# A change to a kernel

A Trainium2 kernel in raw Bass. Each change is traced through the code before it is run; then its result is given, and at the end why.

## The inputs

From the reference program:

~~~python
kernel_name = 'mk_decoder_preln_d1_seqx_r8_3be545'
~~~

The reference program's inputs, by name, type and shape:

~~~text
x: float32 [4, 256, 256]
itok_BxS_13_99985: int32 [4, 256]
ctx_2048: float32 [4, 256, 256]
L0_attn_W_attn: float32 [256, 768]
L0_attn_W_proj: float32 [256, 256]
L0_attn_lambda_q1: float32 [256]
L0_attn_lambda_k1: float32 [256]
L0_attn_lambda_q2: float32 [256]
L0_attn_lambda_k2: float32 [256]
L0_ffn_router_w: float32 [256, 8]
L0_ffn_w1: float32 [8, 256, 1024]
L0_ffn_w2: float32 [8, 512, 256]
L0_ffn_w_gate: float32 [256, 1024]
L0_ffn_w_up: float32 [256, 1024]
L0_ffn_w_down: float32 [1024, 256]
~~~

## The kernel

This version passes the check below. Parts that the changes do not touch are left out, as marked.

~~~python
from contextlib import ExitStack
import numpy as np
import concourse.bass as bass
from concourse import mybir
F32 = mybir.dt.float32
F32R = mybir.dt.float32r
BF16 = mybir.dt.bfloat16
I32 = mybir.dt.int32
U32 = mybir.dt.uint32
ALU = mybir.AluOpType
ACT = mybir.ActivationFunctionType
AXX = mybir.AxisListType.X
P = 128
B, S, D = 4, 256, 256
T = B * S
TT = T // P
TB = S // P
HALF = T // 2
TH = HALF // P
KD = D // P
H = 16
HD = D // H
HP = 32
Q4 = 4
NQ = H // Q4
LAMBDA_INIT = 0.2
SCALE = float(HD // 2) ** -0.5
EPS = 1e-5
Q_PARTS = (0, 0, 1, 0, 2, 1)
K_PARTS = (0, 1, 0, 2, 0, 1)
NT = len(Q_PARTS)
PIECES = (((0, S), (S, HALF)), ((HALF, T),))
KS_ROWS = NT * HD
KA_ROWS = KS_ROWS + 3
XE = 4
VOCAB = 12500
PER_X = VOCAB // XE
E = 8
INTER = 512
SHARED = 1024
NM = (T * 2 + E * (P - 1)) // P
MAGIC = float(0x5F3759DF)
HEADS_IN_SLOT = (2, 2, 1, 1, 2, 1, 1, 1)
HEADS_AT_END = (3, 2)
SBUF_FROM, SBUF_TO = 16512, 229344
HIGH_LAG, LOW_LAG = 2, 3
WARM_UP = 3
def decoder_layer(nc, x, ids, ctxT, w_qk, w_v, w_proj, lam_vecs, router_w, w1, w2, w_gate, w_up, w_down,
                  ident_c, coef_c, iota_c, before_c, tiles_c, out):
    with ExitStack() as ctx:
        places, free = {}, [SBUF_FROM]
        def sb(name, shape, dt=F32, over=None):
            if over is None:
                places[name] = free[0]
                free[0] += -(-int(np.prod(shape[1:])) * mybir.dt.size(dt) // 32) * 32
                assert free[0] <= SBUF_TO
            else:
                places[name] = places[over[0]] + 4 * over[1]
            return nc.alloc_sbuf_tensor_at(name, shape, dt, offset=places[name], align_bytes=32)
        def sem(name):
            return ctx.enter_context(nc.semaphore(name))
        xs = sb("xs", [P, TT, D])
        hn = sb("hn", [P, TT, D])
        hT = sb("hT", [P, KD, T])
# ... lines 65 to 67 left out
        pre = sb("pre", [P, 6144])
# ... lines 69 to 74 left out
        wsg = pre[:, 0:4096].rearrange("p (o k f) -> p o k f", o=2, k=KD)
# ... lines 76 to 99 left out
        ct = sb("ct", [P, XE, KD, D])
        moe = sb("moe", [P, 3584])
        xmask = moe[:, 0:2048].bitcast(BF16).rearrange("p (e t) -> p e t", e=XE)
        xt = moe[:, 0:512].rearrange("p (s d) -> p s d", s=2)
        xtT = moe[:, 512:1024].rearrange("p (s t) -> p s t", s=2)
        ma = moe[:, 1024:2048].rearrange("p (s f) -> p s f", s=2)
        maT = moe[:, 2048:3072].rearrange("p (s f) -> p s f", s=2)
        ysb = moe[:, 3072:3584].rearrange("p (s d) -> p s d", s=2)
        idb = moe[:, 2048:3072].bitcast(I32)
        hTh = sb("hTh", [P, KD, T], F32R, over=("hT", 0))
        hTl = sb("hTl", [P, KD, T], F32R, over=("early", 0))
        cth = sb("cth", [P, XE, KD, D], F32R, over=("mid", 0))
        ctl = sb("ctl", [P, XE, KD, D], F32R, over=("mid", 2048))
        aTh = sb("aTh", [P, XE * KD, HALF], F32R, over=("big", W2O))
        aTl = sb("aTl", [P, XE * KD, HALF], F32R, over=("big", W2O + 4096))
        am = ct[:, :, :, :].rearrange("p e k d -> p (e k d)").rearrange("p (s t) -> p s t", s=4)
        zrow = sb("zrow", [P, D])
        before = sb("before", [P, P])
        beforeb = sb("beforeb", [P, P], BF16)
        onesb = sb("onesb", [P, P], BF16)
        tiles = sb("tiles", [1, NM, E - 1])
        tge = sb("tge", [1, NM, E - 1])
        eidf = sb("eidf", [1, NM])
        eid = sb("eid", [1, NM], I32)
        chosen = sb("chosen", [P, TT, E], BF16)
        cnt = sb("cnt", [P, 6, E])
        posf = sb("posf", [P, TT, E])
        posm = sb("posm", [P, 2, TT, E])
        posr = sb("posr", [P, 2, TT])
        pos = sb("pos", [P, 2 * TT], U32)
        aT = mid[:, 0:4096].rearrange("p (f t) -> p f t", f=8)
        sg = mid[:, 4096:5120].rearrange("p (s t) -> p s t", s=2)
        pm = mid[:, 5120:6144].rearrange("p (s t) -> p s t", s=2)
        msg = pm
        rw = sb("rw", [P, KD, E])
        iota = sb("iota", [P, E])
        lg = sb("lg", [P, TT, E])
        mx8 = sb("mx8", [P, TT, 8])
        ix8 = sb("ix8", [P, TT, 8], U32)
        ixf = sb("ixf", [P, TT, 2])
        oh = sb("oh", [P, 2, TT, E])
        gw = sb("gw", [P, 4, TT])
        w1v = big[:, 0:W2O].rearrange("p (e k f) -> p e k f", e=E, k=KD)
        w2v = big[:, W2O:W2O + E * W2S].rearrange("p (e k n) -> p e k n", e=E, k=INTER // P)
        gat = big[:, 0:2 * TT * D].rearrange("p (r t d) -> p r t d", r=2, t=TT)
        ps_s = [ctx.enter_context(nc.psum_tensor(f"ps_s{i}", [P, 512], F32)) for i in range(2)]
        ps_t = [ctx.enter_context(nc.psum_tensor(f"ps_t{i}", [P, 1024], F32)) for i in range(2)]
        ps_o = ctx.enter_context(nc.psum_tensor("ps_o", [P, 512], F32))
        ps_m = ctx.enter_context(nc.psum_tensor("ps_m", [P, 512], F32))
        FIRST_S = (ps_s[0], ps_s[1], ps_o)
        qk_dram = nc.dram_tensor("qk_parts", (2, 3, KD, P, T), BF16, kind="Internal").ap()
        xp_dram = nc.dram_tensor("routed_rows", (NM * P, D), F32, kind="Internal").ap()
        yp_dram = nc.dram_tensor("routed_out", (NM * P, D), F32, kind="Internal").ap()
        mx_dram = nc.dram_tensor("mx_parts", (3, TB, H, P), BF16, kind="Internal").ap()
# ... lines 154 to 161 left out
        ld_rw = sem("ld_rw")
# ... lines 163 to 170 left out
        hT_sb = sem("hT_sb")
# ... lines 172 to 199 left out
        pool_step = sem("pool_step")
        xp_ps = sem("xp_ps")
        xp_sg = sem("xp_sg")
        xp_pm = sem("xp_pm")
        xa_ok = sem("xa_ok")
        xh_ok = sem("xh_ok")
        xl_ok = sem("xl_ok")
        hl_ok = sem("hl_ok")
        cs_ok = sem("cs_ok")
        xy_ps = sem("xy_ps")
        x2_ok = sem("x2_ok")
        lg_ps = sem("lg_ps")
        lg_sb = sem("lg_sb")
        gd_ok = sem("gd_ok")
        ge_ok = sem("ge_ok")
        ch_ok = sem("ch_ok")
        rk_ps = sem("rk_ps")
        pos_ok = sem("pos_ok")
        eid_ok = sem("eid_ok")
        lt_ok = sem("lt_ok")
        ld_lt = sem("ld_lt")
        ld_ws = sem("ld_ws")
        ld_we = sem("ld_we")
        zr_ok = sem("zr_ok")
# ... lines 224 to 227 left out
        ga_ok = sem("ga_ok")
        gy_ps = sem("gy_ps")
# ... lines 230 to 247 left out
        FS, FB = SHARED // P, INTER // P
        block = ctx.enter_context(nc.Block())
        class Steps:
            def __init__(self, eng, s):
                self.eng, self.s, self.n, self.off = eng, s, 0, None
            def done(self, ins):
                self.n += 1
                ins.then_inc(self.s, 1)
            def wait(self):
                self.eng.wait_ge(self.s, self.n if self.off is None else self.off + self.n)
        @block.sync
        def _(sp):
# ... lines 260 to 267 left out
            sp.dma_start(idb, ids.partition_broadcast(P)).then_inc(ld_ids, 16)
            sp.dma_start(rw[:], router_w.rearrange("(k p) e -> p k e", p=P)).then_inc(ld_rw, 16)
            for hf in range(2):
                tok = slice(hf * HALF, (hf + 1) * HALF)
                for w in range(2):
                    sp.wait_ge(qk_h, 4 * hf + 2 * w + 2)
                    sp.wait_ge(qk_l, 4 * hf + 2 * w + 2)
                    for j in range(3):
                        sp.dma_start(qk_dram[w, j, :, :, tok].rearrange("b p t -> p b t"),
                                     parts[:, w, j, :, tok]).then_inc(qk_out[w], 16)
                for piece, (t0, t1) in enumerate(PIECES[hf]):
                    for dst, w, of in ((qst, 0, Q_PARTS), (kst, 1, K_PARTS)):
# ... lines 280 to 284 left out
            def aug(b):
                sp.wait_ge(nm_ready, b + 1)
                sp.dma_start(mx_dram.rearrange("j t h n -> (t h) j n"), nmp[:, :, :]).then_inc(aug_out, 16)
                sp.wait_ge(aug_out, 16 * b + 16)
                for tt in range(TB):
                    sp.dma_start(qst[KS_ROWS:KA_ROWS, :, bass.ds(b * S + tt * P, P)],
                                 mx_dram[:, tt, :, :]).then_inc(aug_in, 16)
            for b in range(B):
                if b > 0:
                    sp.wait_ge(aug_in, 32 * b)
                aug(b)
                if b == 1:
                    sp.dma_start(ct[:], ctxT).then_inc(ld_ct, 16)
                    sp.wait_ge(zr_ok, 1)
                    sp.dma_start(xp_dram.rearrange("(n p) d -> p n d", p=P),
# ... lines 300 to 302 left out
            for o, w in enumerate((w_gate, w_up)):
                sp.dma_start(wsg[:, o, :, :], w.rearrange("(k p) f -> p k f", p=P)).then_inc(ld_ws, 16)
            sp.dma_start(wsd, w_down.rearrange("(k p) n -> p k n", p=P)).then_inc(ld_ws, 16)
            for e in range(E):
                sp.dma_start(w1v[:, e, :, :], w1[e].rearrange("(k p) f -> p k f", p=P)).then_inc(ld_we, 16)
# ... lines 308 to 310 left out
            def load_rows(i, par):
                sp.wait_ge(xT_ps, i + 1)
                sp.dma_start(xt[:, par, :], xp_dram[bass.ds(i * P, P), :]).then_inc(ld_xt[par], 16)
# ... lines 314 to 323 left out
        def _(pool):
# ... lines 325 to 339 left out
            for e in range(1, XE):
# ... lines 341 to 346 left out
                pool.wait_ge(pool_step, steps)
                pool.tensor_tensor(xmask[:, e - 1, :], xge[:, a, :], xge[:, c, :], ALU.subtract).then_inc(pool_step, 1)
                steps += 1
                pool.wait_ge(pool_step, steps)
                if e == XE - 1:
                    pool.tensor_copy(xmask[:, e, :], xge[:, c, :]).then_inc(mask_ok, 1)
            def vcopy(b, src):
                pool.wait_ge(pv_done, 8 * b + 2)
                pool.tensor_copy(vaug[:, :, :, 0:HD], src).then_inc(vaug_ok, 1)
            pool.wait_ge(v_sb, 4)
            pool.wait_ge(s_const, 2)
            vcopy(0, vall[:, 0:TB, :, :])
            pool.wait_ge(ld_ct, 16)
            pool.wait_ge(qk_out[0], 96)
            pool.wait_ge(qk_out[1], 96)
            pool.tensor_copy(cth[:, :, :, :], ct[:]).then_inc(cs_ok, 1)
            pool.wait_ge(cs_ok, 1)
            pool.tensor_tensor(ctl[:, :, :, :], ct[:], cth[:, :, :, :].bitcast(F32), ALU.subtract).then_inc(cs_ok, 1)
            with pool.Fori(1, B) as b:
                vcopy(b, vall[:, bass.ds(b * TB, TB), :, :])
            pool.wait_ge(mask_ok, 1)
            pool.wait_ge(cs_ok, 2)
            for n in range(2 * XE * KD):
                hf, e, fb = n // 8, (n % 8) // 2, n % 2
                pool.wait_ge(xp_pm, n + 1)
                if n >= 4:
                    pool.wait_ge(xh_ok, n - 3)
                    pool.wait_ge(xl_ok, n - 3)
                pool.tensor_tensor(am[:, n % 4, :], pm[:, n % 2, :], xmask[:, e, hf * HALF:(hf + 1) * HALF],
                                   ALU.mult).then_inc(xa_ok, 1)
            pool.wait_ge(pos_ok, 1)
            pool.wait_ge(zr_out, 16)
            for t in range(TT):
                for r in range(2):
                    pool.indirect_dma_start(out=xp_dram[:, :],
                                            out_offset=bass.IndirectOffsetOnAxis(ap=pos[:, r * TT + t:r * TT + t + 1], axis=0),
                                            in_=hn[:, t, :], in_offset=None).then_inc(scat, 16)
            def store_rows(i, par):
                pool.wait_ge(my_sb, i + 3)
                pool.dma_start(yp_dram[bass.ds(i * P, P), :], ysb[:, par, :]).then_inc(y_out[par], 16)
# ... lines 387 to 398 left out
        def _(act):
            act.dma_start(ident[:], ident_c).then_inc(ld_ident, 16)
            act.dma_start(wqk[:], w_qk).then_inc(ld_wqk, 16)
            act.dma_start(wv[:], w_v).then_inc(ld_wv, 16)
            act.sem_inc(p_ready, 2)
            act.sem_inc(o_evac, 1)
            act.wait_ge(lam_dot, 2)
            act.activation(lam[:, 2:4], lam[:, 0:2], ACT.Exp).then_inc(lam_exp, 1)
            def evac_hT(stage, hf, banks):
                for k in range(KD):
                    n = 4 * stage + 2 * hf + k + 1
                    act.wait_ge(hT_ps, n)
                    act.activation((hTh if stage == 1 else hT)[:, k, hf * HALF:(hf + 1) * HALF], banks[k],
                                   ACT.Copy).then_inc(hT_sb, 1)
            for hf in range(2):
                evac_hT(0, hf, (ps_s[0][:], ps_s[1][:]))
                if hf == 0:
                    act.wait_ge(coef_ok, 1)
                for n in range(4 * hf, 4 * hf + 4):
                    w, blk = (n % 4) // 2, n % 2
                    bank = ps_t[(n % 4) // 2][:, (n % 2) * 512:(n % 2 + 1) * 512]
                    act.wait_ge(qk_ps, n + 1)
                    if n >= 2:
                        act.wait_ge(qk_t, n - 1)
                    sc = coef[:, 0:1] if w == 0 else 1.0
                    act.activation(fq[:, n % 2, :], bank, ACT.Copy, scale=sc).then_inc(qk_f, 1)
                    act.activation(parts[:, w, 0, blk, hf * HALF:(hf + 1) * HALF], bank, ACT.Copy, scale=sc).then_inc(qk_h, 1)
                for i, bank in enumerate((ps_o, ps_m)):
                    t = hf * TH + 2 * i
                    act.wait_ge(v_ps, 2 * hf + i + 1)
                    act.activation(vall[:, t:t + 2, :, :], bank[:].rearrange("p (t h d) -> p t h d", t=2, h=H),
                                   ACT.Copy).then_inc(v_sb, 1)
            def weights(b, i):
                act.wait_ge(t_ready, 8 * b + i + 1)
                act.wait_ge(pv_done, 8 * b + i + 1)
                act.activation(pt[:, i % 2, :], ps_t[i % 2][:], ACT.Exp).then_inc(p_ready, 1)
            def batch(b, following):
                for i in range(2, 8):
                    weights(b, i)
                    if i % 2 == 0 or i == 7:
                        q = i // 2 - 1 if i < 7 else NQ - 1
                        act.wait_ge(pv_done, 8 * b + 2 * q + 4)
                        act.wait_ge(ot_ready, 4 * b + q + 1)
                        act.activation(osb[:, q, :], ps_o[:, 0:S], ACT.Copy).then_inc(o_evac, 1)
                for i in range(2):
                    following(i)
                act.wait_ge(bt_ready, b + 2)
                act.activation(onT.rearrange("p t k n -> p (t k n)"), ps_m[:], ACT.Copy).then_inc(onT_ok, 1)
            for i in range(2):
                weights(0, i)
            with act.Fori(0, B - 1) as b:
                batch(b, lambda i: weights(b + 1, i))
            def hidden_silu(n):
                act.wait_ge(xp_ps, n + 1)
                if n >= 2:
                    act.wait_ge(xp_pm, n - 1)
                act.activation(sg[:, n % 2, :], ps_t[(n % 4) // 2][:, (n % 2) * 512:(n % 2 + 1) * 512],
                               ACT.Silu).then_inc(xp_sg, 1)
            evac_hT(1, 0, (ps_s[0][:], ps_s[1][:]))
            batch(B - 1, hidden_silu)
            LB = (ps_o[:], ps_m[:])
            def hidden_high(n):
                act.wait_ge(xa_ok, n + 1)
                if n == 0:
                    act.wait_ge(pv_done, 8 * B + 2)
                if n == 8:
                    act.wait_ge(xy_ps, TH)
                act.activation(aTh[:, n % 8, :], am[:, n % 4, :], ACT.Copy).then_inc(xh_ok, 1)
            for hf in range(2):
                for n in range(8 * hf, 8 * hf + 8 + HIGH_LAG):
                    if 2 <= n < 8 * hf + 8:
                        hidden_silu(n)
                    if n >= 8 * hf + HIGH_LAG:
                        hidden_high(n - HIGH_LAG)
                evac_hT(1 + hf, 1 - hf, LB)
            def shared_act(hf, fs):
                for f in fs:
                    m = FS * hf + f
                    act.wait_ge(gu_ps, m + 1)
                    if m >= 2:
                        act.wait_ge(ga_ok, m - 1)
                    act.activation(sg[:, m % 2, :], ps_t[m % 2][:, 0:512], ACT.Silu).then_inc(gu_sg, 1)
            def tile_in(i, par):
                act.wait_ge(xT_ps, i + 3)
                act.wait_ge(mu_ps, i + 1)
                act.activation(xtT[:, par, :], ps_o[:, 0:D], ACT.Copy).then_inc(xT_sb, 1)
            def tile_silu(i, par):
                act.wait_ge(mg_ps, i + 1)
                act.wait_ge(ma_ok, i + 1)
                act.activation(msg[:, par, :], ps_t[par][:, 0:INTER], ACT.Silu).then_inc(m_sg, 1)
            def tile_turn(i, par):
                act.wait_ge(at_ps, i + 3)
                act.wait_ge(my_ps, i + 1)
                act.activation(maT[:, par, :], ps_m[:], ACT.Copy).then_inc(at_sb, 1)
            shared_act(0, range(0, 2))
            evac_hT(2, 1, LB)
            shared_act(0, range(2, 4))
            act.wait_ge(gd_ok, 1)
            act.activation(gw[:, 1, :], gw[:, 0, :], ACT.Exp).then_inc(ge_ok, 1)
            shared_act(0, range(4, FS))
            tile_in(0, 0)
            tile_silu(0, 0)
            with act.Fori(0, NM // 2) as j:
                for par in range(2):
                    i = 2 * j + par
                    tile_in(i + 1, 1 - par)
                    tile_turn(i, par)
                    tile_silu(i + 1, 1 - par)
            tile_turn(NM - 1, 0)
            shared_act(1, range(FS))
        @block.vector
        def _(dve):
            mine = Steps(dve, dve_step)
            dve.sem_inc(s_used, 2)
            def layernorm(t0, t1, arrived=lambda t: None):
                for t in range(t0, t1):
                    arrived(t)
                    mine.done(dve.bn_stats(st6[:, t, :], xs[:, t, :]))
                mine.wait()
                for t in range(t0, t1):
                    mine.done(dve.bn_aggr(mv[:, t, :], st6[:, t, :]))
                mine.wait()
                ts = slice(t0, t1)
                var, half, y, a, c = (nw[:, i, ts] for i in range(5))
                mine.done(dve.tensor_scalar(var, mv[:, ts, 1], EPS, None, ALU.add))
                mine.wait()
                mine.done(dve.tensor_scalar(half.bitcast(I32), var.bitcast(I32), 1, None, ALU.logical_shift_right))
                mine.wait()
                mine.done(dve.tensor_scalar(y.bitcast(I32), half.bitcast(I32), -1.0, MAGIC, ALU.mult, ALU.add))
                mine.wait()
                for _ in range(3):
                    mine.done(dve.tensor_tensor(a, y, y, ALU.mult))
                    mine.wait()
                    mine.done(dve.scalar_tensor_tensor(out=c, in0=a, scalar=-0.5, in1=var, op0=ALU.mult, op1=ALU.mult))
                    mine.wait()
                    mine.done(dve.scalar_tensor_tensor(out=y, in0=c, scalar=1.5, in1=y, op0=ALU.add, op1=ALU.mult))
                    mine.wait()
                for t in range(t0, t1):
                    dve.tensor_scalar(hn[:, t, :], xs[:, t, :], mv[:, t, 0:1], nw[:, 2, t:t + 1],
                                      ALU.subtract, ALU.mult).then_inc(h_ready, 1)
            layernorm(0, TH, lambda t: dve.wait_ge(ld_x[0], 16))
            dve.wait_ge(ld_c, 48)
# ... lines 541 to 550 left out
            for hf in range(2):
                for n in range(4 * hf, 4 * hf + 4):
# ... lines 553 to 555 left out
                    dve.wait_ge(qk_h, n + 1)
                    dve.tensor_tensor(tq[:, n % 2, :], fq[:, n % 2, :], high, ALU.subtract).then_inc(qk_t, 1)
                    dve.wait_ge(qk_t, n + 1)
                    mine.done(dve.tensor_copy(middle, tq[:, n % 2, :]))
                    mine.wait()
                    dve.tensor_tensor(low, tq[:, n % 2, :], middle, ALU.subtract).then_inc(qk_l, 1)
            def score_max(n, h, bank):
                dve.wait_ge(s_ready, n + 1)
                dve.tensor_reduce(rmax[:, :, h:h + 1], bank[:].rearrange("p (t s) -> p t s", t=TB),
                                  AXX, ALU.max).then_inc(s_used, 1)
            def minus_max(b):
                dve.wait_ge(rm_T, b + 1)
                if not (isinstance(b, int) and b == 0):
                    dve.wait_ge(aug_out, 16 * b)
                dve.tensor_scalar(nmf[:, 0, :], ps_m[0:2 * H, 0:P], -1.0, None, ALU.mult).then_inc(nm_read, 1)
                dve.wait_ge(nm_read, b + 1)
                mine.done(dve.tensor_copy(nmp[:, 0, :], nmf[:, 0, :]))
# ... lines 573 to 576 left out
                mine.wait()
                dve.tensor_tensor(nmp[:, 2, :], nmf[:, 1, :], nmp[:, 1, :], ALU.subtract).then_inc(nm_ready, 1)
            def normalise(b, q):
                dve.wait_ge(ot_ready, 4 * b + q + 5)
                quad = ps_m[:, 0:TB * P].rearrange("p (t j c) -> p t j c", t=TB, j=Q4)
                mine.done(dve.reciprocal(rcp[:], quad[:, :, :, HD]))
                mine.wait()
                if q == 0:
                    dve.wait_ge(bt_ready, b + 1)
                dve.tensor_tensor(onn[:, :, Q4 * q:Q4 * (q + 1), :], quad[:, :, :, 0:HD],
                                  rcp[:].unsqueeze(3).broadcast_to([P, TB, Q4, HD]), ALU.mult).then_inc(on_ready, 1)
            dve.sem_inc(x1_ok, 1)
            for b in range(2):
# ... lines 590 to 592 left out
                minus_max(b)
            def add_attention(b, tok):
                dve.wait_ge(pr_ready, b + 1)
                dve.scalar_tensor_tensor(out=tok, in0=ps_m[:], scalar=1.0 - LAMBDA_INIT, in1=tok,
                                         op0=ALU.mult, op1=ALU.add).then_inc(x1_ok, 1)
            def batch(b, more, tok):
                heads = iter(range(H))
                def maxima(n):
                    if more:
                        for _ in range(n):
                            h = next(heads)
                            score_max(H * b + 2 * H + h, h, ps_s[h % 2])
# ... lines 605 to 615 left out
            def rows_of(b):
                return xflat[:, bass.ds(b * (TB * D), TB * D)]
# ... lines 618 to 624 left out
            layernorm(0, TH, lambda t: dve.wait_ge(x1_ok, 3))
            def low_hT(stage, hf, banks):
                for k in range(KD):
                    dve.wait_ge(hT_sb, 4 * stage + 2 * hf + k + 1)
                    tok = slice(hf * HALF, (hf + 1) * HALF)
                    dve.tensor_tensor(hTl[:, k, tok], banks[k], hTh[:, k, tok].bitcast(F32), ALU.subtract).then_inc(hl_ok, 1)
            def hidden(n):
                dve.wait_ge(xp_sg, n + 1)
                if n >= 2:
                    dve.wait_ge(xa_ok, n - 1)
                dve.tensor_tensor(pm[:, n % 2, :], ps_t[(n % 4) // 2][:, (n % 2) * 512:(n % 2 + 1) * 512],
                                  sg[:, n % 2, :], ALU.mult).then_inc(xp_pm, 1)
            def hidden_low(n):
                dve.wait_ge(xh_ok, n + 1)
                dve.tensor_tensor(aTl[:, n % 8, :], am[:, n % 4, :], aTh[:, n % 8, :].bitcast(F32),
                                  ALU.subtract).then_inc(xl_ok, 1)
            def add_experts(t):
                dve.wait_ge(xy_ps, t + 1)
                dve.tensor_tensor(xs[:, t, :], ps_s[t % 2][:, 0:D], xs[:, t, :], ALU.add).then_inc(x2_ok, 1)
# ... lines 644 to 668 left out
                if n >= 8 + LOW_LAG:
                    hidden_low(n - LOW_LAG)
            dve.wait_ge(x2_ok, TH)
            layernorm(0, 2)
            for t in range(TH, TH + 2):
                add_experts(t)
            layernorm(2, TH)
            for t in range(TH + 2, TT):
                add_experts(t)
            dve.wait_ge(x2_ok, TT)
            layernorm(TH, TT)
            def shared_mult(hf, fs):
                for f in fs:
                    m = FS * hf + f
                    dve.wait_ge(gu_sg, m + 1)
                    if hf == 1:
                        dve.wait_ge(gy_ps, TH)
                    dve.tensor_tensor(aT[:, f, :], ps_t[m % 2][:, 512:1024], sg[:, m % 2, :], ALU.mult).then_inc(ga_ok, 1)
            shared_mult(0, range(0, 2))
            dve.wait_ge(lg_ps, 1)
            mine.done(dve.tensor_copy(lg[:], ps_o[:, 0:TT * E].rearrange("p (t e) -> p t e", t=TT)))
            mine.wait()
            for t in range(TT):
                mine.done(dve.max(mx8[:, t, :], lg[:, t, :]))
            mine.wait()
            for t in range(TT):
                mine.done(dve.max_index(ix8[:, t, :], mx8[:, t, :], lg[:, t, :]))
            dve.tensor_tensor(gw[:, 0, :], mx8[:, :, 1], mx8[:, :, 0], ALU.subtract).then_inc(gd_ok, 1)
            mine.wait()
            mine.done(dve.tensor_copy(ixf[:], ix8[:, :, 0:2]))
# ... lines 699 to 704 left out
            def shared_add(hf):
                for t in range(hf * TH, hf * TH + TH):
                    dve.wait_ge(gy_ps, t + 1)
                    dve.tensor_tensor(xs[:, t, :], ps_s[t % 2][:, 0:D], xs[:, t, :], ALU.add).then_inc(gy_ok, 1)
# ... lines 709 to 735 left out
            dve.tensor_copy(pos[:], posr[:].rearrange("p r t -> p (r t)")).then_inc(pos_ok, 1)
            dve.wait_ge(ge_ok, 1)
            mine.done(dve.tensor_scalar(gw[:, 2, :], gw[:, 1, :], 1.0, None, ALU.add))
            mine.wait()
            mine.done(dve.reciprocal(gw[:, 3, :], gw[:, 2, :]))
            mine.wait()
            mine.done(dve.tensor_tensor(gw[:, 0, :], gw[:, 3, :], gw[:, 1, :], ALU.mult))
            shared_mult(0, range(4, FS))
            shared_add(0)
            dve.sem_inc(ma_ok, 2)
            dve.sem_inc(my_sb, 2)
            def tile_mult(i, par):
                dve.wait_ge(m_sg, i + 1)
                dve.wait_ge(mu_ps, i + 3)
                dve.wait_ge(at_ps, i + 1)
                dve.tensor_tensor(ma[:, par, :], ps_t[par][:, 512:1024], msg[:, par, :], ALU.mult).then_inc(ma_ok, 1)
            def tile_out(i, par, stored):
                dve.wait_ge(my_ps, i + 3)
                if stored is not None:
                    dve.wait_ge(y_out[par], stored)
                dve.tensor_copy(ysb[:, par, :], ps_s[par][:, 0:D]).then_inc(my_sb, 1)
            tile_mult(0, 0)
            tile_mult(1, 1)
            tile_out(0, 0, None)
            tile_mult(2, 0)
            tile_out(1, 1, None)
            with dve.Fori(1, NM // 2) as j:
                for par in range(2):
                    i = 2 * j + par
                    tile_mult(i + 1, 1 - par)
                    tile_out(i, par, 16 * j)
            tile_out(NM - 1, 0, 16 * (NM // 2))
            shared_mult(1, range(FS))
            for hf in range(2):
                dve.wait_ge(gath[hf], 32 * TH)
                for t in range(hf * TH, hf * TH + TH):
                    dve.wait_ge(gy_ok, TH)
                    for r, w in ((0, 3), (1, 0)):
                        ins = dve.scalar_tensor_tensor(out=xs[:, t, :], in0=gat[:, r, t, :], scalar=gw[:, w, t:t + 1],
                                                       in1=xs[:, t, :], op0=ALU.mult, op1=ALU.add)
                        if r == 0:
                            mine.done(ins)
                            mine.wait()
                    if hf == 0:
                        ins.then_inc(fin_ok, 1)
                    else:
                        mine.done(ins)
                        mine.wait()
# ... lines 784 to 786 left out
        @block.tensor
        def _(pe):
            def transposes(stage, hf, banks):
                for k in range(KD):
                    pe.wait_ge(h_ready, 8 * stage + TH * (hf + 1))
                    n = 4 * stage + 2 * hf + k
                    if n >= 2:
                        pe.wait_ge(hT_sb, n - 1)
                    if n >= 6:
                        pe.wait_ge(hl_ok, min(n - 5, 4))
                    for t in range(TH):
                        last = pe.transpose(banks[k][:, t * P:(t + 1) * P], hn[:, hf * TH + t, k * P:(k + 1) * P], ident[:])
                    last.then_inc(hT_ps, 1)
            pe.sem_inc(pv_done, 2)
            pe.sem_inc(xT_ps, 2)
            pe.sem_inc(mu_ps, 2)
            pe.sem_inc(my_ps, 2)
            pe.sem_inc(at_ps, 2)
            pe.wait_ge(ld_ident, 16)
            for _ in range(WARM_UP):
                pe.matmul(ps_t[0][:, 0:512], ident[:], ident[:].unsqueeze(1).broadcast_to([P, 4, P]), start=True, stop=True)
            pe.wait_ge(ld_wqk, 16)
            for hf in range(2):
                tok = slice(hf * HALF, (hf + 1) * HALF)
                transposes(0, hf, ps_s)
                pe.wait_ge(hT_sb, 2 * hf + 2)
                for n in range(4 * hf, 4 * hf + 4):
                    if hf == 1:
# ... lines 815 to 822 left out
                for i, bank in enumerate((ps_o, ps_m)):
# ... lines 824 to 830 left out
                    last.then_inc(v_ps, 1)
            def scores(bank, h, rows, keys):
                for tt in range(TB):
                    last = pe.matmul(bank[:, tt * S:(tt + 1) * S], rows(h, tt), keys(h), start=True, stop=True)
                last.then_inc(s_ready, 1)
            def rows_of(b):
                return (lambda h, tt: qst[0:KS_ROWS, h, bass.ds(b * S + tt * P, P)],
                        lambda h: kst[0:KS_ROWS, h, bass.ds(b * S, S)])
            def max_rows(b):
                pe.wait_ge(s_used, H * b + H + 2)
                pe.transpose(ps_m[0:2 * H, 0:P], rmax[:, :, :].rearrange("p t h -> p (t h)"), ident[:]).then_inc(rm_T, 1)
            def exps_in(b, i):
                q, st = i // 2, i % 2
                if i == 0:
                    pe.wait_ge(aug_in, 32 * b + 32)
                pe.wait_ge(p_ready, 8 * b + i + 1)
                for j in range(Q4):
                    h = Q4 * q + j
                    last = pe.matmul(ps_t[i % 2][:, j * S:(j + 1) * S], kst[0:KA_ROWS, h, bass.ds(b * S + st * P, P)],
                                     qst[0:KA_ROWS, h, bass.ds(b * S, S)], start=True, stop=True)
                last.then_inc(t_ready, 1)
            def batch(b, more, following, fill=lambda n: None):
# ... lines 853 to 855 left out
                def maxima(n):
                    if more:
                        for _ in range(n):
                            h = next(heads)
                            pe.wait_ge(s_used, H * b + 2 * H + h + 1)
                            scores(ps_s[h % 2], h, rows, keys)
                def values(i):
                    q, st = i // 2, i % 2
                    pe.wait_ge(p_ready, 8 * b + i + 3)
                    if st == 0:
                        pe.wait_ge(o_evac, 4 * b + q + 1)
                    for j in range(Q4):
                        h = Q4 * q + j
                        last = pe.matmul(ps_o[HP * j:HP * (j + 1), 0:S], vaug[:, st, h, :], pt[:, i % 2, j * S:(j + 1) * S],
                                         start=(st == 0), stop=(st == TB - 1))
                    last.then_inc(pv_done, 1)
                def turn_quad(q):
                    pe.wait_ge(o_evac, 4 * b + q + 2)
                    if q == 0:
                        pe.wait_ge(x1_ok, b + 1)
                        pe.wait_ge(nm_read, b + 2 if more else B)
                    else:
                        pe.wait_ge(on_ready, 4 * b + q)
                    for tt in range(TB):
                        last = pe.transpose(ps_m[:, tt * P:(tt + 1) * P], osb[:, q, tt * P:(tt + 1) * P], ident[:])
                    last.then_inc(ot_ready, 1)
# ... lines 882 to 919 left out
            for b in range(2):
                pe.wait_ge(qk_in[b], 192)
                rows, keys = rows_of(b)
                for h in range(H):
                    n = H * b + h
                    if n >= len(FIRST_S):
                        pe.wait_ge(s_used, n + 3 - len(FIRST_S))
                    scores(FIRST_S[n % len(FIRST_S)], h, rows, keys)
                if b == 1:
# ... lines 929 to 941 left out
            def experts_up(n):
                hf, e, fb = n // 8, (n % 8) // 2, n % 2
                if n == 0:
                    pe.wait_ge(cs_ok, 2)
                    pe.wait_ge(hl_ok, 2)
                    pe.wait_ge(p_ready, 8 * B + 2)
                if n >= 4:
                    pe.wait_ge(xp_pm, n - 3)
                if n == 8:
                    pe.wait_ge(hl_ok, 4)
                bank = ps_t[(n % 4) // 2][:, (n % 2) * 512:(n % 2 + 1) * 512]
                w, tok = slice(fb * P, (fb + 1) * P), slice(hf * HALF, (hf + 1) * HALF)
# ... lines 954 to 958 left out
            for hf in range(2):
                for n in range((4, 8)[hf], 8 * hf + 8):
                    experts_up(n)
                for ts in ((0, 1), (2,), (3,)):
                    for i in range(XE * KD):
                        if ts[0] == 0:
                            pe.wait_ge(xl_ok, 8 * hf + i + 1)
                        for t in ts:
                            if i == 0 and hf * TH + t >= 2:
                                pe.wait_ge(x2_ok, hf * TH + t - 1)
                            rows = slice(t * P, (t + 1) * P)
                            for j, (u, v) in enumerate(((aTh, cth), (aTh, ctl), (aTl, cth))):
                                last = pe.matmul(ps_s[t % 2][:, 0:D], u[:, i, rows], v[:, i // 2, i % 2, :],
                                                 start=(i == 0 and j == 0), stop=(i == XE * KD - 1 and j == 2))
                            if i == XE * KD - 1:
                                last.then_inc(xy_ps, 1)
                    if hf == 0 and ts[0] == 0:
                        transposes(1, 1, (ps_o, ps_m))
            transposes(2, 0, (ps_o, ps_m))
            def shared_up(hf, fs):
                tok = slice(hf * HALF, (hf + 1) * HALF)
                for f in fs:
                    m = FS * hf + f
                    if m >= 2:
                        pe.wait_ge(ga_ok, m - 1)
                    for o in range(2):
                        for k in range(KD):
                            last = pe.matmul(ps_t[m % 2][:, o * 512:(o + 1) * 512], wsg[:, o, k, f * P:(f + 1) * P],
                                             hT[:, k, tok], start=(k == 0), stop=(k == KD - 1))
                    last.then_inc(gu_ps, 1)
            def shared_down(hf):
                pe.wait_ge(ga_ok, FS * (hf + 1))
                for t in range(TH):
                    tt = hf * TH + t
                    if t >= 2:
                        pe.wait_ge((gy_ok, fin_ok)[hf], tt - 1)
                    for f in range(FS):
                        last = pe.matmul(ps_s[tt % 2][:, 0:D], aT[:, f, t * P:(t + 1) * P], wsd[:, f, :],
                                         start=(f == 0), stop=(f == FS - 1))
                    last.then_inc(gy_ps, 1)
            pe.wait_ge(xp_pm, 16)
            pe.wait_ge(ld_ws, 48)
            pe.wait_ge(hT_sb, 10)
            shared_up(0, range(0, 2))
            transposes(2, 1, (ps_o, ps_m))
            pe.wait_ge(ld_rw, 16)
            pe.wait_ge(hT_sb, 12)
            for tt in range(TT):
                for k in range(KD):
                    last = pe.matmul(ps_o[:, tt * E:(tt + 1) * E], hT[:, k, tt * P:(tt + 1) * P], rw[:, k, :],
                                     start=(k == 0), stop=(k == KD - 1))
            last.then_inc(lg_ps, 1)
            shared_up(0, range(2, 4))
            pe.wait_ge(ch_ok, 1)
            pe.wait_ge(lt_ok, 2)
            pe.matmul(ps_m[:, 0:TT * E], beforeb[:], chosen[:].rearrange("p t e -> p (t e)"), start=True, stop=False,
                      skip_group_check=True)
            for t in range(TT - 1):
                later = TT - 1 - t
                pe.matmul(ps_m[:, (t + 1) * E:TT * E], onesb[:], chosen[:, t:t + 1, :].broadcast_to([P, later, E]),
                          start=False, stop=False, skip_group_check=True)
            for t in range(TT):
                last = pe.matmul(ps_m[:, TT * E:TT * E + E], onesb[:], chosen[:, t, :], start=False, stop=(t == TT - 1),
                                 skip_group_check=True)
            last.then_inc(rk_ps, 1)
            shared_up(0, range(4, FS))
            shared_down(0)
            def expert_of(i):
                return pe.value_load(eid[0:1, bass.ds(i, 1)], min_val=0, max_val=E - 1)
            def turn_rows(i, par, loads):
                pe.wait_ge(ld_xt[par], loads)
                pe.wait_ge(xT_sb, i) if not isinstance(i, int) or i > 0 else None
                for k in range(KD):
                    last = pe.transpose(ps_o[:, k * P:(k + 1) * P], xt[:, par, k * P:(k + 1) * P], ident[:])
                last.then_inc(xT_ps, 1)
            def up(i, par):
                e = expert_of(i)
                pe.wait_ge(xT_sb, i + 1)
                pe.wait_ge(ma_ok, i + 1)
                for o, done in ((0, mg_ps), (1, mu_ps)):
                    for k in range(KD):
                        last = pe.matmul(ps_t[par][:, o * 512:(o + 1) * 512], xtT[:, par, k * P:(k + 1) * P],
                                         big[:, bass.ds(e * W1S + (2 * k + o) * INTER, INTER)],
                                         start=(k == 0), stop=(k == KD - 1))
                    last.then_inc(done, 1)
            def turn_hidden(i, par):
                pe.wait_ge(ma_ok, i + 3)
                pe.wait_ge(at_sb, i) if not isinstance(i, int) or i > 0 else None
                for f in range(FB):
                    last = pe.transpose(ps_m[:, f * P:(f + 1) * P], ma[:, par, f * P:(f + 1) * P], ident[:])
                last.then_inc(at_ps, 1)
            def down(i, par):
                e = expert_of(i)
                pe.wait_ge(at_sb, i + 1)
                pe.wait_ge(my_sb, i + 1)
                for f in range(FB):
                    last = pe.matmul(ps_s[par][:, 0:D], maT[:, par, f * P:(f + 1) * P],
                                     big[:, bass.ds(e * W2S + W2O + f * D, D)], start=(f == 0), stop=(f == FB - 1))
                last.then_inc(my_ps, 1)
            pe.wait_ge(eid_ok, 1)
            pe.wait_ge(ld_we, 16 * 2 * E)
            pe.wait_ge(gy_ok, TH)
            turn_rows(0, 0, 16)
            up(0, 0)
            with pe.Fori(0, NM // 2) as j:
                for par in range(2):
                    i = 2 * j + par
                    turn_rows(i + 1, 1 - par, 16 * j + 16 * (par + 1))
                    turn_hidden(i, par)
                    up(i + 1, 1 - par)
                    down(i, par)
            turn_hidden(NM - 1, 0)
            down(NM - 1, 0)
            pe.wait_ge(ma_ok, NM + 2)
            pe.wait_ge(my_sb, NM + 2)
            shared_up(1, range(FS))
            shared_down(1)
def _consts():
    p = np.arange(P)
    ident = np.eye(P, dtype=np.float32)
    first = (p % HD) < HD // 2
    coef = np.stack([np.where(first, SCALE, 0.0), np.where(first, 0.0, -SCALE)], axis=1).astype(np.float32)
    iota = np.tile(np.arange(E, dtype=np.float32), (P, 1))
    before = (p[:, None] < p[None, :]).astype(np.float32)
    tiles = np.repeat(np.arange(NM, dtype=np.float32)[:, None], E - 1, axis=1)[None]
    return {"ident": ident, "coef": coef, "iota": iota, "before": before, "tiles": tiles}
def kernel(x, itok_BxS_13_99985, ctx_2048, L0_attn_W_attn, L0_attn_W_proj, L0_attn_lambda_q1, L0_attn_lambda_k1,
# ... lines 1086 to 1089 left out
    C = D // 2
# ... lines 1091 to 1110 left out
    for name, a in arrays.items():
        a = np.ascontiguousarray(a)
        feeds[f"in_{name}"] = a
        args.append(nc.dram_tensor(f"in_{name}", a.shape, mybir.dt.from_np(a.dtype), kind="ExternalInput").ap())
    args.append(nc.dram_tensor("out_0", (B, S, D), F32, kind="ExternalOutput").ap())
# ... lines 1116 to 1119 left out
~~~

## The check

Each version is built for the chip and then run in the instruction-level simulator with its race detector on. The run must end, and the outputs must be finite and agree with the reference within bounds. A version can fail by a data race, a semaphore race, a deadlock, NaN or inf, wrong values, a read of memory that it has not written, or a refusal by the build. The simulator fills memory that was never written with NaN and refuses most reads of bytes that still belong to an earlier tile.

## Change 1, to the kernel above

~~~diff
--- before.py
+++ after.py
@@ -112,6 +112,12 @@
         ctl = sb("ctl", [P, XE, KD, D], F32R, over=("mid", 2048))
         aTh = sb("aTh", [P, XE * KD, HALF], F32R, over=("big", W2O))
         aTl = sb("aTl", [P, XE * KD, HALF], F32R, over=("big", W2O + 4096))
+        rw = sb("rw", [P, KD, E])
+        rwh = sb("rwh", [P, KD, E], F32R)
+        rwl = sb("rwl", [P, KD, E], F32R)
+        wsh = [sb("wsh_a", [P, 2, KD, INTER], F32R, over=("moe", 1536)),
+               sb("wsh_b", [P, 2, KD, INTER], F32R, over=("ct", 0))]
+        wsl = sb("wsl", [P, 2, KD, SHARED], F32R, over=("pre", 0))
         am = ct[:, :, :, :].rearrange("p e k d -> p (e k d)").rearrange("p (s t) -> p s t", s=4)
         zrow = sb("zrow", [P, D])
         before = sb("before", [P, P])
@@ -131,7 +137,6 @@
         sg = mid[:, 4096:5120].rearrange("p (s t) -> p s t", s=2)
         pm = mid[:, 5120:6144].rearrange("p (s t) -> p s t", s=2)
         msg = pm
-        rw = sb("rw", [P, KD, E])
         iota = sb("iota", [P, E])
         lg = sb("lg", [P, TT, E])
         mx8 = sb("mx8", [P, TT, 8])
@@ -206,6 +211,9 @@
         xl_ok = sem("xl_ok")
         hl_ok = sem("hl_ok")
         cs_ok = sem("cs_ok")
+        rs_ok = sem("rs_ok")
+        wh_ok = sem("wh_ok")
+        wl_ok = sem("wl_ok")
         xy_ps = sem("xy_ps")
         x2_ok = sem("x2_ok")
         lg_ps = sem("lg_ps")
@@ -362,6 +370,10 @@
             pool.tensor_copy(cth[:, :, :, :], ct[:]).then_inc(cs_ok, 1)
             pool.wait_ge(cs_ok, 1)
             pool.tensor_tensor(ctl[:, :, :, :], ct[:], cth[:, :, :, :].bitcast(F32), ALU.subtract).then_inc(cs_ok, 1)
+            pool.wait_ge(ld_rw, 16)
+            pool.tensor_copy(rwh[:], rw[:]).then_inc(rs_ok, 1)
+            pool.wait_ge(rs_ok, 1)
+            pool.tensor_tensor(rwl[:], rw[:], rwh[:].bitcast(F32), ALU.subtract).then_inc(rs_ok, 1)
             with pool.Fori(1, B) as b:
                 vcopy(b, vall[:, bass.ds(b * TB, TB), :, :])
             pool.wait_ge(mask_ok, 1)
@@ -374,6 +386,13 @@
                     pool.wait_ge(xl_ok, n - 3)
                 pool.tensor_tensor(am[:, n % 4, :], pm[:, n % 2, :], xmask[:, e, hf * HALF:(hf + 1) * HALF],
                                    ALU.mult).then_inc(xa_ok, 1)
+            for i in range(2):
+                pool.wait_ge(wh_ok, i + 1)
+                fs = slice(i * INTER, (i + 1) * INTER)
+                pool.tensor_tensor(wsl[:, :, :, fs].rearrange("p o k f -> p (o k) f"),
+                                   wsg[:, :, :, fs].rearrange("p o k f -> p (o k) f"),
+                                   wsh[i][:, :, :, :].bitcast(F32).rearrange("p o k f -> p (o k) f"),
+                                   ALU.subtract).then_inc(wl_ok, 1)
             pool.wait_ge(pos_ok, 1)
             pool.wait_ge(zr_out, 16)
             for t in range(TT):
@@ -408,7 +427,7 @@
                 for k in range(KD):
                     n = 4 * stage + 2 * hf + k + 1
                     act.wait_ge(hT_ps, n)
-                    act.activation((hTh if stage == 1 else hT)[:, k, hf * HALF:(hf + 1) * HALF], banks[k],
+                    act.activation((hT if stage == 0 else hTh)[:, k, hf * HALF:(hf + 1) * HALF], banks[k],
                                    ACT.Copy).then_inc(hT_sb, 1)
             for hf in range(2):
                 evac_hT(0, hf, (ps_s[0][:], ps_s[1][:]))
@@ -470,7 +489,15 @@
                         hidden_silu(n)
                     if n >= 8 * hf + HIGH_LAG:
                         hidden_high(n - HIGH_LAG)
-                evac_hT(1 + hf, 1 - hf, LB)
+                if hf == 0:
+                    evac_hT(1, 1, LB)
+            act.wait_ge(ld_ws, 48)
+            for i, left in enumerate((xa_ok, xl_ok)):
+                act.wait_ge(left, 2 * XE * KD)
+                act.activation(wsh[i][:, :, :, :].rearrange("p o k f -> p (o k) f"),
+                               wsg[:, :, :, i * INTER:(i + 1) * INTER].rearrange("p o k f -> p (o k) f"),
+                               ACT.Copy).then_inc(wh_ok, 1)
+            evac_hT(2, 0, LB)
             def shared_act(hf, fs):
                 for f in fs:
                     m = FS * hf + f
@@ -496,6 +523,7 @@
             act.wait_ge(gd_ok, 1)
             act.activation(gw[:, 1, :], gw[:, 0, :], ACT.Exp).then_inc(ge_ok, 1)
             shared_act(0, range(4, FS))
+            shared_act(1, range(0, FS // 2))
             tile_in(0, 0)
             tile_silu(0, 0)
             with act.Fori(0, NM // 2) as j:
@@ -505,7 +533,7 @@
                     tile_turn(i, par)
                     tile_silu(i + 1, 1 - par)
             tile_turn(NM - 1, 0)
-            shared_act(1, range(FS))
+            shared_act(1, range(FS // 2, FS))
         @block.vector
         def _(dve):
             mine = Steps(dve, dve_step)
@@ -675,6 +703,7 @@
             layernorm(2, TH)
             for t in range(TH + 2, TT):
                 add_experts(t)
+            low_hT(2, 0, (ps_o[:], ps_m[:]))
             dve.wait_ge(x2_ok, TT)
             layernorm(TH, TT)
             def shared_mult(hf, fs):
@@ -685,6 +714,7 @@
                         dve.wait_ge(gy_ps, TH)
                     dve.tensor_tensor(aT[:, f, :], ps_t[m % 2][:, 512:1024], sg[:, m % 2, :], ALU.mult).then_inc(ga_ok, 1)
             shared_mult(0, range(0, 2))
+            low_hT(2, 1, (ps_o[:], ps_m[:]))
             dve.wait_ge(lg_ps, 1)
             mine.done(dve.tensor_copy(lg[:], ps_o[:, 0:TT * E].rearrange("p (t e) -> p t e", t=TT)))
             mine.wait()
@@ -742,6 +772,7 @@
             mine.done(dve.tensor_tensor(gw[:, 0, :], gw[:, 3, :], gw[:, 1, :], ALU.mult))
             shared_mult(0, range(4, FS))
             shared_add(0)
+            shared_mult(1, range(0, FS // 2))
             dve.sem_inc(ma_ok, 2)
             dve.sem_inc(my_sb, 2)
             def tile_mult(i, par):
@@ -765,7 +796,7 @@
                     tile_mult(i + 1, 1 - par)
                     tile_out(i, par, 16 * j)
             tile_out(NM - 1, 0, 16 * (NM // 2))
-            shared_mult(1, range(FS))
+            shared_mult(1, range(FS // 2, FS))
             for hf in range(2):
                 dve.wait_ge(gath[hf], 32 * TH)
                 for t in range(hf * TH, hf * TH + TH):
@@ -793,7 +824,7 @@
                     if n >= 2:
                         pe.wait_ge(hT_sb, n - 1)
                     if n >= 6:
-                        pe.wait_ge(hl_ok, min(n - 5, 4))
+                        pe.wait_ge(hl_ok, n - 5)
                     for t in range(TH):
                         last = pe.transpose(banks[k][:, t * P:(t + 1) * P], hn[:, hf * TH + t, k * P:(k + 1) * P], ident[:])
                     last.then_inc(hT_ps, 1)
@@ -981,10 +1012,13 @@
                     m = FS * hf + f
                     if m >= 2:
                         pe.wait_ge(ga_ok, m - 1)
+                    high, fh, fw = wsh[f // 4], slice(f % 4 * P, (f % 4 + 1) * P), slice(f * P, (f + 1) * P)
                     for o in range(2):
                         for k in range(KD):
-                            last = pe.matmul(ps_t[m % 2][:, o * 512:(o + 1) * 512], wsg[:, o, k, f * P:(f + 1) * P],
-                                             hT[:, k, tok], start=(k == 0), stop=(k == KD - 1))
+                            terms = ((high[:, o, k, fh], hTh), (high[:, o, k, fh], hTl), (wsl[:, o, k, fw], hTh))
+                            for j, (u, v) in enumerate(terms):
+                                last = pe.matmul(ps_t[m % 2][:, o * 512:(o + 1) * 512], u, v[:, k, tok],
+                                                 start=(k == 0 and j == 0), stop=(k == KD - 1 and j == 2))
                     last.then_inc(gu_ps, 1)
             def shared_down(hf):
                 pe.wait_ge(ga_ok, FS * (hf + 1))
@@ -998,15 +1032,17 @@
                     last.then_inc(gy_ps, 1)
             pe.wait_ge(xp_pm, 16)
             pe.wait_ge(ld_ws, 48)
-            pe.wait_ge(hT_sb, 10)
+            pe.wait_ge(wl_ok, 1)
+            pe.wait_ge(hl_ok, 6)
             shared_up(0, range(0, 2))
             transposes(2, 1, (ps_o, ps_m))
-            pe.wait_ge(ld_rw, 16)
-            pe.wait_ge(hT_sb, 12)
+            pe.wait_ge(rs_ok, 2)
+            pe.wait_ge(hl_ok, 8)
             for tt in range(TT):
-                for k in range(KD):
-                    last = pe.matmul(ps_o[:, tt * E:(tt + 1) * E], hT[:, k, tt * P:(tt + 1) * P], rw[:, k, :],
-                                     start=(k == 0), stop=(k == KD - 1))
+                rows = slice(tt * P, (tt + 1) * P)
+                terms = [(u[:, k, rows], v[:, k, :]) for k in range(KD) for u, v in ((hTh, rwh), (hTh, rwl), (hTl, rwh))]
+                for j, (u, v) in enumerate(terms):
+                    last = pe.matmul(ps_o[:, tt * E:(tt + 1) * E], u, v, start=(j == 0), stop=(j == len(terms) - 1))
             last.then_inc(lg_ps, 1)
             shared_up(0, range(2, 4))
             pe.wait_ge(ch_ok, 1)
@@ -1021,8 +1057,10 @@
                 last = pe.matmul(ps_m[:, TT * E:TT * E + E], onesb[:], chosen[:, t, :], start=False, stop=(t == TT - 1),
                                  skip_group_check=True)
             last.then_inc(rk_ps, 1)
+            pe.wait_ge(wl_ok, 2)
             shared_up(0, range(4, FS))
             shared_down(0)
+            shared_up(1, range(0, FS // 2))
             def expert_of(i):
                 return pe.value_load(eid[0:1, bass.ds(i, 1)], min_val=0, max_val=E - 1)
             def turn_rows(i, par, loads):
@@ -1071,7 +1109,7 @@
             down(NM - 1, 0)
             pe.wait_ge(ma_ok, NM + 2)
             pe.wait_ge(my_sb, NM + 2)
-            shared_up(1, range(FS))
+            shared_up(1, range(FS // 2, FS))
             shared_down(1)
 def _consts():
     p = np.arange(P)
~~~

### Trace

1. Hunks in order.
- Allocations: `rw` moves up; new `rwh`, `rwl` (F32R); `wsh_a` over `moe`+1536, `wsh_b` over `ct`, `wsl` over `pre`+0.
- Old `rw` line removed.
- New semaphores `rs_ok`, `wh_ok`, `wl_ok`.
- Pool splits `rw` into `rwh`, `rwl`.
- Pool writes `wsl` = `wsg` − `wsh[i]` per half.
- `evac_hT` stage 2 now writes `hTh`.
- Act: two copies into `wsh[i]`, then `evac_hT(2, 0, LB)`.
- Act and DVE: f 0..3 of shared half 1 move before the tile loop.
- DVE: `low_hT(2, 0)`, `low_hT(2, 1)` added.
- PE `transposes`: `hl_ok` wait becomes `n - 5`.
- PE `shared_up` and router: three F32R terms; waits on `wl_ok`, `hl_ok`, `rs_ok`; `hT_sb` 10/12 and `ld_rw` waits removed.
- PE: `shared_up(1, 0..3)` before the loop, 4..7 after.

2. Footprints, in words per partition. `wsh_a` is 2·2·512 = 2048, so `moe` 1536..3584. That covers the upper half of `xmask` (0:2048), `ma[:, 1]` (1536:2048), `maT`/`idb` (2048:3072) and `ysb` (3072:3584). `wsh_b` is 2048, all of `ct`, hence `am`. `wsl` is 4096, exactly `wsg` (`pre` 0:4096). New space is `rwh` + `rwl`, 128 bytes; the total cannot be formed from the printed lines.

3. Does the write of `wsh_a` destroy live data? `act.wait_ge(xa_ok, 16)` follows pool's last `xmask` read (n = 15). `xmask` writes precede those reads through `mask_ok`, and it derives from `idb`; those `idb` lines are left out. For `wsh_b`: `xl_ok` 16 follows every `hidden_low` read of `am`, each after `xh_ok` n+1, which follows act's read. `ct` readers finished at `cs_ok` 2, waited by pool before the `am` writes. Both writes are covered.

4. `wsl` in place. Pool waits `wh_ok` i+1, so act has read that half of `wsg` after `ld_ws` 48. Output and in0 have identical addresses element for element. Half 0 written by pool and half 1 read by act are disjoint columns. All operands are in SBUF, legal for GpSimd. Whether the builder accepts an output under a second name over its input, the Trainium skill does not say.

5. `rwh`/`rwl`: pool waits `ld_rw` 16, then `rs_ok` 1 between the two ops; PE waits `rs_ok` 2. The `rw` DMA is issued early on SP, so no cycle arises.

6. `hl_ok` counts. Stage 1 gives 4 (`experts_up` waits 2 and 4). `low_hT(2,0)` gives 5, 6 and `low_hT(2,1)` gives 7, 8. `transposes(2,0)`: n = 8, 9 wait 3, 4, the reads of `ps_o`, `ps_m` by `low_hT(1,1)`. `transposes(2,1)`: n = 10, 11 wait 5, 6. Each bank waits for its own reader. The router writes `ps_o` after `hl_ok` 8, which follows `hT_sb` 11, 12; that replaces the removed `hT_sb` 12, and `hl_ok` 6 replaces `hT_sb` 10.

7. Rewriting `hTl` in stage 2. `low_hT(2,0)` waits `hT_sb` 9, after `hT_ps` 9, incremented by a transpose issued after all `experts_up` matmuls. The Trainium skill (PSUM — Partial Sum Buffer) states that matmuls start and complete in program order, so old readers are done. What else lies in `early` and `pre` is in lines left out.

8. Can the new order deadlock before the loop? Act's `xa_ok` 16 and `xl_ok` 16 come from pool and DVE work needing only `xh_ok` 16, already issued. `low_hT(2,0)` needs `transposes(2,0)`, which needs `h_ready` 20 from `layernorm(2, TH)` earlier on DVE, and PE's `x2_ok` ≤ 6. `low_hT(2,1)` needs `evac_hT(2,1)` after `shared_act(0, 0..1)`, which needs `gu_ps` 2, after `wl_ok` 1 and `hl_ok` 6. `shared_mult(1, 0..3)` needs `gy_ps` 4 from `shared_down(0)`, issued before `shared_up(1, 0..3)`. m = 8 waits `ga_ok` 7, m = 11 waits `ga_ok` 10. No cycle.

9. `aT` f 0..3 is written after `gy_ps` 4, so `shared_down(0)` has read it. It stays in `mid` 0:2048 through the loop, where only `msg` (5120:6144) is printed as written. Safe.

10. First trips of the tile loop against the moved work: is `ps_t` free when `up` writes it? m = 10 uses `ps_t[0]`, m = 11 uses `ps_t[1]`. DVE reads `ps_t[0][:, 512:1024]` for m = 10 and increments `ga_ok` to 11. PE's last `ga_ok` wait is 10. Then:
- `pe.wait_ge(gy_ok, TH)`: `shared_add(0)` precedes `shared_mult(1, ...)`, so it does not cover these reads.
- `up(0, 0)` waits `xT_sb` 1, from `tile_in(0,0)`, an act instruction after `shared_act` m = 11, whose last wait is `ga_ok` 10.
- It waits `ma_ok` 1, met by `dve.sem_inc(ma_ok, 2)`.

The Trainium skill (PSUM — Partial Sum Buffer) states that a sequencer-side increment waits only for earlier instructions to be dispatched, not completed. So the increment does not show that the m = 10 and m = 11 reads ended. In the old code `shared_down(0)` waited `ga_ok` 8 for all earlier reads; nothing now waits `ga_ok` 11 or 12 before the loop. `up(0,0)` writes `ps_t[0][:, 512:1024]` with no completion edge from the m = 10 read, and `up(1,1)` (`ma_ok` 2) likewise against m = 11. This is a write-after-read race on PSUM.

11. `wsh_a` in the loop. Its last PE read is m = 11. `maT[:, 0]` is written by `tile_turn(0,0)` after `at_ps` 3; `ma[:, 1]` after `mu_ps` 4; `ysb[:, 0]` after `my_ps` 3. Each comes from a later PE instruction, so these close by matmul order. After the loop f = 4..7 give `f // 4` = 1, `wsh_b`, which the loop does not touch; this is why only half moved.

12. After the loop. m = 12 waits `ga_ok` 11, plus `ma_ok` NM+2 = 25 (NM = (2048+1016)//128 = 23; 2 + 23 `tile_mult`). m = 15 waits 14, and `shared_down(1)` waits 16. Counts agree.

13. Values. `wsh·hTh + wsh·hTl + wsl·hTh` drops only low×low, as in the expert path. Each group has `start` on its first term; `o` = 0, 1 are separate banks. Router groups in `ps_o` run one after another, so clearing bits leaves the finished data intact. Column slices `fh` and `fw` match (f = 5: `wsh_b` 128:256, `wsl` 640:768).

14. Weighing. Builder refusal of the overlays is not shown by printed lines. Counts, deadlock and values close. The open fault is step 10: DVE's reads of `ps_t` for m = 10, 11 are tied to the `up` matmuls only by a sequencer `sem_inc`. It closes only if the detector treats that increment as ordered after earlier DVE work. The forecast is a data race on `ps_t[0]` at `up(0, 0)`.

Verdict before the run: it fails with a data race (chance of passing: 33 in 100).

### Result

The version failed with a data race.

~~~text
PsumBankConflict: PSUM bank conflict (core 0): PE WRITE(ps_t0) and the earlier DVE READ(ps_t0) both use PSUM bank 3, partitions 0-31, and nothing orders them: the earlier instruction is DVE instruction #421 and engine PE is only synchronized with DVE instructions through #420.
Prior Instruction I-1724 : DVE TensorTensor wait:S[gy_ps]>=4 out=[dt.float32@mid_63_set+1024:[[6144, 128], [1, 512]]] in=[dt.float32@ps_t0_set+512:[[1024, 128], [1, 512]], dt.float32@mid_63_set+4096:[[6144, 128], [1, 512]]] op=AluOpType.mult  update:S[ga_ok]++1
Current Instruction I-3759 :  PE Matmult out=[dt.float32@ps_t0_set+512:[[1024, 128], [1, 512]]] in=[dt.float32@big_61_set:R[PE_tmp_3757][[24576, 128], [1, 512]], dt.float32@moe_68_set+512:[[3584, 128], [1, 128]]] start_tensor_calc=True stop_tensor_calc=False tile_size=(128, 128) tile_position=(0, 0) 
~~~

## Trying a fix

Step 10 found this fault. DVE #421, writing `mid` at 1024 (`f` = 2, so `m` = 10), reads `ps_t0`+512; `up(0, 0)` overwrites it while PE is ordered only through #420. PE needs `ga_ok` at 12 before the loop, covering `m` = 11 too.

~~~diff
--- before.py
+++ after.py
@@ -1096,4 +1096,5 @@
             pe.wait_ge(eid_ok, 1)
             pe.wait_ge(ld_we, 16 * 2 * E)
+            pe.wait_ge(ga_ok, FS + FS // 2)
             pe.wait_ge(gy_ok, TH)
             turn_rows(0, 0, 16)
~~~

`ga_ok` reaches 12 when the reads for `m` = 8 to 11 have completed, so both `ps_t` tiles are free before `up` writes them. All four products need only `gu_ps` and `gy_ps` counts issued earlier on PE, and `shared_act` precedes `tile_in(0, 0)`, so no cycle appears. The remaining risk is a later fault hidden so far, such as a loop-time use of `early` in left-out lines; the printed overlays close, so passing is likely. Chance of passing: 83 in 100.

The patched version passed the check.

The run confirms the wait; the patched version was not run on a chip. It cures the fault and keeps the moved work. "PE needs `ga_ok` at 12" is too strong: 11 closes m = 10, and m = 11 is already ordered before `up(1, 1)`. "need only `gu_ps` and `gy_ps`" is false: the products wait on `gu_sg`, which act raises. On `early` the forecast guessed at left-out lines.

## Why change 1 failed

The deciding rule is in the Trainium skill (PSUM — Partial Sum Buffer): a sequencer-only instruction waits only for dispatch, so `dve.sem_inc(ma_ok, 2)` is no completion signal. Before the change, `pe.wait_ge(ga_ok, FS * (hf + 1))` in `shared_down(0)` covered every shared product ahead of the loop.

On a chip (not run), an overlap would raise `PSUM_COLLISION` and give wrong reads, as that page states.

The trace in hindsight. Step 10 decided it and named the reported pair.

Step 10, "`up(1,1)` (`ma_ok` 2) likewise against m = 11", is false. `turn_hidden(0, 0)` precedes `up(1, 1)` and waits `ma_ok` 3, raised on completion of `tile_mult(0, 0)`, a later DVE instruction; the message counts order "through" an instruction number. Step 14 repeats it for m = 11.

Step 2, "the upper half of `xmask`", is false: 1536:2048 of 0:2048 is the last quarter.

Step 8, "needing only `xh_ok` 16", is false: pool's product for n = 15 waits `xp_pm` 16, `xh_ok` 12 and `xl_ok` 12. Act's `hidden_high(15)` has already waited `xa_ok` 16, so no cycle follows.

The result settles step 14's doubt: the detector does not count this `sem_inc` as completion of the read for m = 10. It also settles step 4's: the build accepted `wsl` over `wsg`.

Steps 3, 6 and 7 rested in part on left-out lines (`idb`, the call `low_hT(1, 1)`, `early`); the patched version's pass shows no fault there.

To carry over. When a stage that reads a PSUM bank is moved ahead of a loop that reuses the bank, check that the next matmul into it is ordered after the completion of the last moved read of that bank. Its own wait or an earlier one on its engine can give that order, on the increment of that read or of a later instruction of the reading engine, directly or through other engines. A `sem_inc` that primes a counter, with no wait for that read and no drain ahead of it on its engine, does not give that order.
